# Layer-0 PSUM scheduling reworked: quads issued even pairs first, the waits between layer 0 and the x1 adds recounted, prologue reordered

A Trainium2 kernel in raw Bass, reviewed for correctness before it was run.

## The reference

~~~python
import numpy as np
import jax
import jax.numpy as jnp
def _softmax(x, axis=-1):
    return jax.nn.softmax(x, axis=axis)
def _gelu(x):
    return jax.nn.gelu(x, approximate=True)
def _silu(x):
    return jax.nn.silu(x)
def _sigmoid(x):
    return jax.nn.sigmoid(x)
def _layernorm(x, axis=-1, eps=1e-05):
    m = jnp.mean(x, axis=axis, keepdims=True)
    v = jnp.var(x, axis=axis, keepdims=True)
    return (x - m) / jnp.sqrt(v + eps)
def _scatter_add(tgt, idx, src, axis=0):
    return tgt.at[idx].add(src)
def _segment_sum(src, seg, n):
    return jax.ops.segment_sum(src, seg, n)
kernel_name = 'mk_cond_resid_d2_seqx_r4_0cd306'
def setup_inputs(seed: int=0):
    np.random.seed(seed)
    _w = jnp.asarray
    def _rec_inputs():
        import jax
        import jax.numpy as jnp
        _rk = jax.random.key(seed)
        x = -0.000125 + 0.9999 * jax.random.normal(jax.random.fold_in(_rk, 1), (128, 64, 512), jnp.float32)
        _lenS = 64 - jax.random.randint(jax.random.fold_in(_rk, 7), (128,), 0, max(1, 64 // 4) + 1, jnp.int32)
        _lenS2 = 64 - jax.random.randint(jax.random.fold_in(_rk, 8), (128,), 0, max(1, 64 // 4) + 1, jnp.int32)
        itok_B_0_7 = jax.random.randint(jax.random.fold_in(_rk, 11), (128,), 0, 8, jnp.int32)
        fside_8xS_0 = -0.00162727 + 0.0609077 * jax.random.normal(jax.random.fold_in(_rk, 12), (8, 64), jnp.float32)
        itok_B_0_6 = jax.random.randint(jax.random.fold_in(_rk, 13), (128,), 0, 7, jnp.int32)
        return (x, itok_B_0_7, fside_8xS_0, itok_B_0_6)
    x, itok_B_0_7, fside_8xS_0, itok_B_0_6 = _rec_inputs()
    def _L0_cond_setup():
        import jax, jax.numpy as jnp
        import numpy as np
        B, C, T = (64, 64, 512)
        D, N = (64, 8)
        key = jax.random.key(seed)
        k_x, k_s, k_w, k_b = jax.random.split(key, 4)
        scale = 1.0 / np.sqrt(C)
        x = jax.random.normal(k_x, (B, C, T), dtype=jnp.float32)
        subjects = jax.random.randint(k_s, (B,), 0, N, dtype=jnp.int64)
        weights = jax.random.normal(k_w, (N, C, D), dtype=jnp.float32) * scale
        bias = jax.random.normal(k_b, (N, D), dtype=jnp.float32) * scale
        return {'x': x, 'subjects': subjects, 'weights': weights, 'bias': bias}
    _L0_cond_all = _L0_cond_setup()
    _L0_cond_in = {k: v for k, v in _L0_cond_all.items() if k in ('weights',)}
    del _L0_cond_all
    def _L1_cond_setup():
        import jax, jax.numpy as jnp
        import numpy as np
        B, T, D_IN, D_OUT = (16, 512, 512, 512)
        N_ADAPTERS, RANK = (8, 16)
        key = jax.random.key(seed)
        k_x, k_w, k_a, k_b, k_s, k_idx = jax.random.split(key, 6)
        x = jax.random.normal(k_x, (B, T, D_IN), dtype=jnp.float32)
        W = jax.random.normal(k_w, (D_OUT, D_IN), dtype=jnp.float32) * (1.0 / np.sqrt(D_IN))
        A = jax.random.normal(k_a, (N_ADAPTERS, RANK, D_IN), dtype=jnp.float32) * 0.02
        Bm = jax.random.normal(k_b, (N_ADAPTERS, D_OUT, RANK), dtype=jnp.float32) * 0.02
        scalings = jnp.ones((N_ADAPTERS,), dtype=jnp.float32)
        adapter_idx = jax.random.randint(k_idx, (B,), 0, N_ADAPTERS, dtype=jnp.int32)
        return {'x': x, 'W': W, 'A': A, 'Bm': Bm, 'scalings': scalings, 'adapter_idx': adapter_idx}
    _L1_cond_all = _L1_cond_setup()
    _L1_cond_in = {k: v for k, v in _L1_cond_all.items() if k in ('W', 'A', 'Bm', 'scalings')}
    del _L1_cond_all
    return {'x': x, 'itok_B_0_7': itok_B_0_7, 'fside_8xS_0': fside_8xS_0, 'itok_B_0_6': itok_B_0_6, 'L0_cond_weights': _L0_cond_in['weights'], 'L1_cond_W': _L1_cond_in['W'], 'L1_cond_A': _L1_cond_in['A'], 'L1_cond_Bm': _L1_cond_in['Bm'], 'L1_cond_scalings': _L1_cond_in['scalings']}
def reference(x, itok_B_0_7, fside_8xS_0, itok_B_0_6, L0_cond_weights, L1_cond_W, L1_cond_A, L1_cond_Bm, L1_cond_scalings):
    import jax
    import jax.numpy as jnp
    def _L0_cond_ref(x, subjects, weights, bias):
        import jax, jax.numpy as jnp
        import numpy as np
        B, C, T = (64, 64, 512)
        D, N = (64, 8)
        w = weights[subjects]
        b = bias[subjects]
        out = jnp.einsum('bct,bcd->bdt', x, w)
        out = out + b[:, :, None]
        return out
    def _L1_cond_ref(x, W, A, Bm, scalings, adapter_idx):
        import jax, jax.numpy as jnp
        import numpy as np
        B, T, D_IN, D_OUT = (16, 512, 512, 512)
        N_ADAPTERS, RANK = (8, 16)
        H = jnp.einsum('btd,od->bto', x, W)
        A_b = A[adapter_idx]
        B_b = Bm[adapter_idx]
        s_b = scalings[adapter_idx]
        xa = jnp.einsum('btd,brd->btr', x, A_b)
        delta = jnp.einsum('btr,bor->bto', xa, B_b)
        delta = jax.lax.stop_gradient(delta * s_b[:, None, None])
        return H + delta
    x = x + _L0_cond_ref(x, itok_B_0_7, L0_cond_weights, fside_8xS_0)
    x = x + _L1_cond_ref(x, L1_cond_W, L1_cond_A, L1_cond_Bm, L1_cond_scalings, itok_B_0_6)
    return x
_drawn_inputs = setup_inputs
def setup_inputs(seed=0):
    import zlib
    import numpy as np
    out = dict(_drawn_inputs(seed))
    spreads = {'L1_cond_scalings': (1.0, 0.2)}
    factors = {}
    for name, (base, spread) in spreads.items():
        noise = np.random.default_rng([zlib.crc32(name.encode()), seed]).standard_normal(out[name].shape)
        drawn = base * np.exp(spread * noise) if base else spread * noise
        out[name] = jnp.asarray(drawn.astype(out[name].dtype))
    for name, factor in factors.items():
        out[name] = (out[name] * factor).astype(out[name].dtype)
    return out
~~~

## The kernel before

This version failed with a data race:

~~~text
PsumBankConflict: PSUM bank conflict (core 0): PE WRITE(ps) and the earlier DVE READ(ps) both use PSUM bank 0, partitions 0-31, and nothing orders them: the earlier instruction is DVE instruction #42 and engine PE is only synchronized with DVE instructions through #40. Two engines may not access one 2048-byte PSUM bank within the same 32-partition quadrant at the same time, reads included and whether or not their bytes overlap (here partitions 0-127 on DVE and 0-63 on PE): the bank is one single-ported RAM per partition and the hardware does not arbitrate. On trn2 the NEFF runs to completion and NRT reports TRAINIUM_NC_ERROR_TYPE_PSUM_COLLISION (NRT_EXEC_COMPLETED_WITH_ERR, code 1004), a colliding read can return corrupted data and a colliding Activation or DVE write is mostly dropped; measured for every pairing of a PE write, an Activation read or write and a DVE read or write in one block, clean across quadrants and across banks. Order the two with a semaphore wait, or put them on different banks. (neuron-cc's scheduler fences such pairs, in a pass concourse does not run; Tile serializes the accesses to each PSUM bank.)
Prior Instruction I-1846 : DVE TensorTensor wait:S[l0_done]>=1 out=[dt.float32@x1_set:[[1024, 128], [1, 512]]] in=[dt.float32@ps_set:[[4096, 128], [64, 4], [512, 2], [1, 64]], dt.float32@bias_pair_set:[[512, 128], [0, 4], [1, 128]]] op=AluOpType.add  update:S[x1_ready]++1
[cut]
~~~

~~~python
from contextlib import ExitStack
import concourse.bass as bass
from concourse import mybir
F32 = mybir.dt.float32
F32R = mybir.dt.float32r
BF16 = mybir.dt.bfloat16
I32 = mybir.dt.int32
ALU = mybir.AluOpType
ACT = mybir.ActivationFunctionType
AX_X = mybir.AxisListType.X
ds = bass.ds
def cond_residual_layers(nc, x, subject, bias, adapter, w, W, A, Bm, scal, out):
    B, C, T = x.shape
    S = w.shape[0]
    K, R, _ = A.shape
    P = 128
    TC = T // P
    G = 4
    GR = G * R
    assert 2 * C == P and T % P == 0 and T * 4 == 2048 and GR <= 64 and K == S == 8
    PAIRS = B // 2
    MIXED = K // 2
    XR = 4
    OR = 4
    AHEAD = 7
    L0_QUAD = 4
    HELD = 4
    W_BATCH, W_AHEAD, W_SUBJECT, W_PLACE = 0, 2, 4, 6
    HEAD = 4
    BODY = 8
    BODIES = 6
    TAIL = HEAD + BODY * BODIES
    assert PAIRS == 64 and BODIES == K - 2 and TAIL % 4 == 0 and TAIL <= PAIRS - MIXED
    with ExitStack() as ctx:
        def sb(name, shape, dt=F32):
            return ctx.enter_context(nc.sbuf_tensor(name, shape, dt))
        def sem(name):
            return ctx.enter_context(nc.semaphore(name))
        m_hi = sb("m_hi", [P, K * TC * T], F32R)
        m_lo = sb("m_lo", [P, K * TC * T], F32R)
        wt = sb("wt", [P, TC, T])
        b_parts = sb("b_parts", [P, T], F32R)
        a_f = sb("a_f", [GR, T])
        a_parts = sb("a_parts", [P, T], F32R)
        b_nat = sb("b_nat", [P, K, TC * R])
        b_dup = sb("b_dup", [P, TC, P // R, R])
        x_ring = sb("x_ring", [P, XR, T])
        o_ring = sb("o_ring", [P, OR, T])
        w_nat = o_ring
        p_all = sb("p_all", [P, S, C])
        bias_all = sb("bias_all", [P, S, C])
        p_pair = sb("p_pair", [P, XR, C])
        bias_pair = sb("bias_pair", [P, XR, P])
        x1 = sb("x1", [P, 2, TC, P])
        x1_hi = sb("x1_hi", [P, HELD, TC, P], F32R)
        x1_lo = sb("x1_lo", [P, HELD, TC, P], F32R)
        m_f = sb("m_f", [P, 2, T])
        ident = sb("ident", [P, P])
        before = sb("before", [P, P])
        ones = sb("ones", [P, P])
        before_b = sb("before_b", [P, P], BF16)
        ones_b = sb("ones_b", [P, P], BF16)
        ident_b = sb("ident_b", [P, P], BF16)
        ident_halves = sb("ident_halves", [P, C])
        scal_all = sb("scal_all", [P, K])
        neg = sb("neg", [P, 2])
        iota_i = sb("iota_i", [P, B], I32)
        iota = sb("iota", [P, B])
        pid_i = sb("pid_i", [P, 1], I32)
        ids_i = sb("ids_i", [P, 2], I32)
        ids = sb("ids", [P, 2])
        vals = sb("vals", [P, 3], BF16)
        onehot = sb("onehot", [P, K], BF16)
        cnt_i = sb("cnt_i", [P, 2, K], I32)
        even_odd = sb("even_odd", [P, 2, K])
        key = sb("key", [P, K])
        prec = sb("prec", [P, K, K])
        prec_n = sb("prec_n", [P, 2, K, K])
        at_place = sb("at_place", [P, K, K])
        start = sb("start", [P, 2, K])
        last = sb("last", [P, K])
        quant = sb("quant", [P, 3, K])
        quant_b = sb("quant_b", [P, 3])
        small = sb("small", [P, 2])
        place = sb("place", [P, B], BF16)
        table = sb("table", [1, PAIRS * 8], I32)
        order = sb("order", [1, K], I32)
        order_f = sb("order_f", [1, K])
        ps = ctx.enter_context(nc.psum_tensor("ps", [P, 8, 512], F32))
        b_turned_at = ps[:, 4, :].rearrange("p (c n) -> p n c", c=TC)
        def l0_out(u):
            cols = TC * C * (u // 2 % 2)
            return ps[:, 6 * (u % 2):6 * (u % 2) + 2, cols:cols + TC * C]
        ids_in = sem("ids_in")
        subject_in = sem("subject_in")
        w_in = [sem(f"w_in{c}") for c in range(TC)]
        w0_in = sem("w0_in")
        bias_in = sem("bias_in")
        bnat_in = sem("bnat_in")
        scal_in = sem("scal_in")
        consts = sem("consts")
        consts_b = sem("consts_b")
        p_ready = sem("p_ready")
        dve_step = sem("dve_step")
        oh_ready = sem("oh_ready")
        counted = sem("counted")
        place_ready = sem("place_ready")
        batches_tabled = sem("batches_tabled")
        others_tabled = sem("others_tabled")
        order_ready = sem("order_ready")
        batches_ready = sem("batches_ready")
        others_ready = sem("others_ready")
        wt_turned = sem("wt_turned")
        wt_copied = sem("wt_copied")
        b_nat_ready = sem("b_nat_ready")
        b_dupped = sem("b_dupped")
        b_turned = sem("b_turned")
        b_rounded = sem("b_rounded")
        b_ready = sem("b_ready")
        warmed = sem("warmed")
        a_in = sem("a_in")
        a_rounded = sem("a_rounded")
        a_ready = sem("a_ready")
        m_summed = sem("m_summed")
        m_added = sem("m_added")
        m_hi_ready = sem("m_hi_ready")
        m_ready = sem("m_ready")
        x_in = [sem(f"x_in{i}") for i in range(XR)]
        pair_ready = sem("pair_ready")
        l0_done = sem("l0_done")
        x1_ready = sem("x1_ready")
        x1_hi_ready = sem("x1_hi_ready")
        x1_lo_ready = sem("x1_lo_ready")
        l1_done = sem("l1_done")
        out_ready = sem("out_ready")
        out_odd_ready = sem("out_odd_ready")
        even_out = [sem(f"even_out{i}") for i in range(OR)]
        odd_out = [sem(f"odd_out{i}") for i in range(OR)]
        def at_least(eng, s, v):
            if not isinstance(v, int) or v > 0:
                eng.wait_ge(s, v)
        def pairs(eng, step, head=HEAD):
            for j in range(head):
                step(j, j, None)
            with eng.Fori(0, BODIES) as n:
                for u in range(BODY):
                    step(n * BODY + (head + u), (head + u) % 8, n)
            for j in range(head + BODY * BODIES, PAIRS):
                step(j, j % 8, None)
        def tiles_of(j, u, n):
            if n is not None:
                return {5: [(n + 2, 0)], 7: [(n + 2, 1)], 1: [(n + 2, 2)], 3: [(n + 2, 3)]}.get(u, [])
            return {1: [(1, 0)], 2: [(1, 1)], 3: [(1, 2), (1, 3)]}.get(j, [])
        def split_at(j, u, n):
            if n is not None:
                return {4: [(n + 1, 3)], 6: [(n + 2, 0)], 0: [(n + 2, 1)], 2: [(n + 2, 2)]}.get(u, [])
            return {2: [(1, 0)], 3: [(1, 1)], TAIL: [(K - 1, 3)]}.get(j, [])
        def makes_parts(j, u, n):
            if n is None:
                return 1 if j == 0 else None
            return n + 2 if u == HEAD else None
        def n_of_mixed(j):
            return j - (PAIRS - MIXED) if isinstance(j, int) and j >= PAIRS - MIXED else None
        def words(eng, regs, where, most):
            eng.load(regs, where)
            return [eng.snap(r, min_val=0, max_val=most) for r in regs]
        def after(j, u, each):
            return j * (each // XR) + (each - each // XR * (u % XR))
        block = ctx.enter_context(nc.Block())
        @block.sync
        def _(sp):
            with nc.allow_non_contiguous_dma(reason="indices, one per partition"):
                sp.dma_start(ids_i[:, 0:1], adapter.rearrange("(b a) -> b a", a=1)).then_inc(ids_in, 16)
            sp.dma_start(b_nat[:], Bm.rearrange("k (p c) r -> p k (c r)", c=TC)).then_inc(bnat_in, 16)
            for half in range(2):
                sp.dma_start(p_all[C * half:C * half + C], w.rearrange("s c d -> c s d")).then_inc(w0_in, 16)
            def load_w(c):
                cols = slice(c * P, c * P + P)
                sp.dma_start(w_nat[:, :, cols], W[:, cols].rearrange("(o p) t -> p o t", p=P)).then_inc(w_in[c], 16)
            load_w(0)
            load_w(1)
            regs = [sp.alloc_register(f"sp_word{i}") for i in range(4)]
            def load_a(i):
                k, = words(sp, regs[:1], order[0:1, ds(i, 1)], K - 1)
                at_least(sp, a_ready, i)
                sp.dma_start(a_f[:], A[ds(k, 1)].to_broadcast([G, R, T])).then_inc(a_in, 16)
            def load_x(j, slot, b):
                at_least(sp, l0_done, j - XR + 1)
                for half in range(2):
                    sp.dma_start(x_ring[C * half:C * half + C, slot, :], x[ds(b[half], 1)]
                                 .rearrange("b c t -> (b c) t")).then_inc(x_in[slot], 16)
            sp.wait_ge(order_ready, 1)
            load_a(0)
            load_w(2)
            sp.dma_start(bias_all[:], bias.rearrange("s d -> (s d)").rearrange("(a n) -> a n", a=1)
                         .to_broadcast([P, S * C]).rearrange("p (s d) -> p s d", s=S)).then_inc(bias_in, 16)
            load_w(3)
            sp.wait_ge(batches_ready, 1)
            for j in range(XR):
                load_x(j, j, words(sp, regs[:2], table[0:1, j * 8:j * 8 + 2], B - 1))
            load_a(1)
            for j in range(XR, AHEAD):
                load_x(j, j % XR, words(sp, regs[:2], table[0:1, j * 8:j * 8 + 2], B - 1))
            def step(j, u, n):
                if n is not None and u == HEAD - 1:
                    load_a(n + 2)
                more = not isinstance(j, int) or j + AHEAD < PAIRS
                b = words(sp, regs[:4 if more else 1], table[0:1, ds(j * 8, 4 if more else 1)], B - 1)
                if more:
                    load_x(j + AHEAD, (u + AHEAD) % XR, b[W_AHEAD:W_AHEAD + 2])
                sp.wait_ge(out_ready, j + 1)
                sp.dma_start(out[ds(b[0], 1)].rearrange("b c t -> (b c) t"),
                             o_ring[0:C, u % OR, :]).then_inc(even_out[u % OR], 16)
            pairs(sp, step, HEAD - 1)
            for slot in range(OR):
                sp.wait_ge(even_out[slot], 16 * (PAIRS // OR))
                sp.wait_ge(odd_out[slot], 16 * (PAIRS // OR))
        @block.gpsimd
        def _(pool):
            nc.gpsimd.iota(iota_i[:], [[1, B]], base=0, channel_multiplier=0).then_inc(consts, 1)
            nc.gpsimd.iota(pid_i[:], [[0, 1]], base=0, channel_multiplier=1).then_inc(consts, 1)
            nc.gpsimd.memset(ones[:], 1.0).then_inc(consts, 1)
            nc.gpsimd.memset(ident[:], 0.0).then_inc(consts, 1)
            pool.wait_ge(consts, 4)
            nc.gpsimd.affine_select(out=before[:], in_=ones[:], compare_op=ALU.is_gt, fill=0.0, base=0,
                                    pattern=[[1, P]], channel_multiplier=-1).then_inc(consts, 1)
            nc.gpsimd.affine_select(out=ident[:], in_=ident[:], compare_op=ALU.not_equal, fill=1.0, base=0,
                                    pattern=[[-1, P]], channel_multiplier=1).then_inc(consts, 1)
            nc.gpsimd.memset(neg[:], 0.0).then_inc(consts, 1)
            pool.wait_ge(consts, 7)
            nc.gpsimd.affine_select(out=neg[:, 0:1], in_=neg[:, 0:1], compare_op=ALU.is_gt, fill=-1.0,
                                    base=2 * R, pattern=[[0, 1]], channel_multiplier=-1).then_inc(consts, 1)
            nc.gpsimd.affine_select(out=neg[:, 1:2], in_=neg[:, 1:2], compare_op=ALU.is_gt, fill=-1.0,
                                    base=R, pattern=[[0, 1]], channel_multiplier=-1).then_inc(consts, 1)
            pool.wait_ge(consts, 9)
            nc.gpsimd.affine_select(out=neg[:, 1:2], in_=neg[:, 1:2], compare_op=ALU.is_gt, fill=0.0,
                                    base=2 * R, pattern=[[0, 1]], channel_multiplier=-1).then_inc(consts, 1)
            pool.wait_ge(consts, 10)
            nc.gpsimd.affine_select(out=neg[:, 1:2], in_=neg[:, 1:2], compare_op=ALU.is_gt, fill=-1.0,
                                    base=3 * R, pattern=[[0, 1]], channel_multiplier=-1).then_inc(consts, 1)
            nc.gpsimd.memset(b_dup[:], 0.0).then_inc(consts, 1)
            pool.wait_ge(consts, 12)
            nc.gpsimd.memset(a_parts[GR:P, :].bitcast(F32), 0.0).then_inc(consts, 1)
            pool.wait_ge(consts, 13)
            pool.wait_ge(bnat_in, 16)
            pool.wait_ge(scal_in, 16)
            nc.gpsimd.tensor_tensor(b_nat[:], b_nat[:], scal_all[:].unsqueeze(2).to_broadcast([P, K, TC * R]),
                                    ALU.mult).then_inc(b_nat_ready, 1)
            pool.wait_ge(b_nat_ready, 1)
            regs = [pool.alloc_register(f"pool_word{i}") for i in range(2)]
            def dup_b(i):
                k, = words(pool, regs[:1], order[0:1, ds(i, 1)], K - 1)
                at_least(pool, b_turned, i)
                nc.gpsimd.tensor_copy(b_dup[:, :, 0:G, :], b_nat[:, ds(k, 1), :].rearrange("p k (c r) -> p (k c) r", c=TC)
                                      .unsqueeze(2).to_broadcast([P, TC, G, R])).then_inc(b_dupped, 1)
            pool.wait_ge(order_ready, 1)
            dup_b(0)
            pool.wait_ge(w0_in, 32)
            pool.wait_ge(consts_b, 4)
            nc.gpsimd.tensor_tensor(p_all[:], p_all[:], ident_halves[:].unsqueeze(1).to_broadcast([P, S, C]),
                                    ALU.add).then_inc(p_ready, 1)
            pool.wait_ge(b_dupped, 1)
            pool.wait_ge(p_ready, 1)
            pool.wait_ge(others_ready, 2)
            def step(j, u, n):
                place_at = n + 2 if n is not None and u == HEAD else 1 if n is None and j == 1 else None
                if place_at is not None:
                    dup_b(place_at)
                    pool.wait_ge(b_dupped, place_at + 1)
                slot = u % XR
                at_least(pool, x1_ready, j - XR + 1)
                s = words(pool, regs, table[0:1, ds(j * 8 + W_SUBJECT, 2)], S - 1)
                def place_p(half):
                    rows = slice(C * half, C * half + C)
                    nc.gpsimd.tensor_copy(p_pair[rows, slot, :], p_all[rows, ds(s[half], 1), :]
                                          .rearrange("p s d -> p (s d)")).then_inc(pair_ready, 1)
                at_least(pool, pair_ready, j * 4)
                place_p(1)
                pool.wait_ge(pair_ready, j * 4 + 1)
                place_p(0)
                if isinstance(j, int) and j == 0:
                    pool.wait_ge(bias_in, 16)
                for half in range(2):
                    nc.gpsimd.tensor_copy(bias_pair[:, slot, C * half:C * half + C], bias_all[:, ds(s[half], 1), :]
                                          .rearrange("p s d -> p (s d)")).then_inc(pair_ready, 1)
            pairs(pool, step)
        @block.vector
        def _(dve):
            steps = [0]
            def did(ins):
                steps[0] += 1
                ins.then_inc(dve_step, 1)
                return steps[0]
            def need(number):
                dve.wait_ge(dve_step, number)
            def tt(o, a, b, op):
                return did(nc.vector.tensor_tensor(o, a, b, op))
            counts, earlier = ps[:, 0, 0:K], ps[:, 0, K:2 * K]
            over_k = [P, K, K]
            dve.wait_ge(consts, 2)
            iota_done = did(nc.vector.tensor_copy(iota[:], iota_i[:]))
            dve.wait_ge(consts, 6)
            nc.vector.tensor_copy(ones_b[:], ones[:]).then_inc(consts_b, 1)
            nc.vector.tensor_copy(before_b[:], before[:]).then_inc(consts_b, 1)
            nc.vector.tensor_copy(ident_b[:], ident[:]).then_inc(consts_b, 1)
            nc.vector.tensor_tensor(ident_halves[:], ident[:, 0:C], ident[:, C:2 * C], ALU.add).then_inc(consts_b, 1)
            dve.wait_ge(ids_in, 16)
            need(did(nc.vector.tensor_copy(ids[:, 0:1], ids_i[:, 0:1])))
            nc.vector.tensor_scalar(onehot[:], iota[:, 0:K], ids[:, 0:1], None, ALU.is_equal).then_inc(oh_ready, 1)
            dve.wait_ge(counted, 1)
            key_done = did(nc.vector.scalar_tensor_tensor(out=key[:], in0=counts, scalar=float(K), in1=iota[:, 0:K],
                                                          op0=ALU.mult, op1=ALU.subtract))
            cnt_done = did(nc.vector.tensor_copy(cnt_i[:, 0], counts))
            need(key_done)
            prec_done = tt(prec[:], key[:].unsqueeze(1).to_broadcast(over_k), key[:].unsqueeze(2).to_broadcast(over_k),
                           ALU.is_gt)
            need(cnt_done)
            odd_done = did(nc.vector.tensor_scalar(cnt_i[:, 1], cnt_i[:, 0], 1, None, ALU.bitwise_and))
            need(prec_done)
            place_of_done = did(nc.vector.tensor_reduce(quant[:, 1, :], prec[:], AX_X, ALU.add))
            need(odd_done)
            did(nc.vector.tensor_copy(even_odd[:, 1], cnt_i[:, 1]))
            even_done = tt(even_odd[:, 0], counts, cnt_i[:, 1], ALU.subtract)
            need(place_of_done)
            at_done = tt(at_place[:], quant[:, 1, :].unsqueeze(1).to_broadcast(over_k),
                         iota[:, 0:K].unsqueeze(2).to_broadcast(over_k), ALU.is_equal)
            need(even_done)
            prec_n_done = [tt(prec_n[:, h], prec[:], even_odd[:, h].unsqueeze(1).to_broadcast(over_k), ALU.mult)
                           for h in range(2)][-1]
            need(at_done)
            at_done = tt(at_place[:], at_place[:], iota[:, 0:K].unsqueeze(1).to_broadcast(over_k), ALU.mult)
            need(prec_n_done)
            start_done = did(nc.vector.tensor_reduce(start[:].rearrange("p h k -> p (h k)"),
                                                     prec_n[:].rearrange("p h k m -> p (h k) m"), AX_X, ALU.add))
            need(at_done)
            order_done = did(nc.vector.tensor_reduce(order_f[:], at_place[0:1], AX_X, ALU.add))
            need(start_done)
            tt(quant[:, 0, :], start[:, 0], earlier, ALU.add)
            left_done = tt(start[:, 1], start[:, 1], start[:, 0], ALU.subtract)
            need(order_done)
            nc.vector.tensor_copy(order[:], order_f[:]).then_inc(order_ready, 1)
            whole_done = did(nc.vector.tensor_reduce(small[:, 0:1], even_odd[:, 0], AX_X, ALU.add))
            last_done = tt(last[:], even_odd[:, 0], earlier, ALU.is_equal)
            did(nc.vector.tensor_copy(vals[:, 0:1], pid_i[:]))
            need(whole_done)
            need(did(nc.vector.scalar_tensor_tensor(out=start[:, 1], in0=start[:, 1], scalar=small[:, 0:1],
                                                    in1=even_odd[:, 0], op0=ALU.add, op1=ALU.subtract)))
            need(tt(quant[:, 2, :], last[:], start[:, 1], ALU.mult))
            need(tt(quant[:], quant[:], onehot[:].unsqueeze(1).to_broadcast([P, 3, K]), ALU.mult))
            dve.wait_ge(subject_in, 16)
            did(nc.vector.tensor_copy(vals[:, 1:2], ids_i[:, 1:2]))
            need(did(nc.vector.tensor_reduce(quant_b[:], quant[:], AX_X, ALU.add)))
            did(nc.vector.tensor_copy(vals[:, 2:3], quant_b[:, 1:2]))
            nc.vector.tensor_scalar(place[:], iota[:], quant_b[:, 2:3], quant_b[:, 0:1],
                                    ALU.subtract, ALU.is_equal).then_inc(place_ready, 1)
            dve.wait_ge(batches_tabled, 1)
            rows_of = table[:].rearrange("a (j e) -> a j e", e=8)
            batches = ps[0:1, 1, 0:B].rearrange("a (j h) -> a j h", h=2)
            did(nc.vector.tensor_copy(rows_of[:, :, W_BATCH:W_BATCH + 2], batches))
            need(did(nc.vector.tensor_copy(rows_of[:, 0:PAIRS - AHEAD, W_AHEAD:W_AHEAD + 2], batches[:, AHEAD:, :])))
            nc.vector.memset(small[:, 1:2], 0.0).then_inc(batches_ready, 1)
            def a_split(i):
                dve.wait_ge(a_rounded, i + 1)
                nc.vector.scalar_tensor_tensor(out=a_parts[0:GR, :], in0=a_parts[0:GR, :], scalar=neg[0:GR, 0:1], in1=a_f[:],
                                               op0=ALU.mult, op1=ALU.add).then_inc(a_ready, 1)
            def b_split(i):
                dve.wait_ge(b_rounded, i + 1)
                nc.vector.scalar_tensor_tensor(out=b_parts[:], in0=b_parts[:], scalar=neg[:, 1:2], in1=b_turned_at,
                                               op0=ALU.mult, op1=ALU.add).then_inc(b_ready, 1)
            def m_add(t, chunk):
                dve.wait_ge(m_summed, t + 1)
                if isinstance(t, int) and t < TC:
                    dve.wait_ge(wt_copied, t + 1)
                at_least(dve, m_ready, t - 1)
                nc.vector.tensor_tensor(m_f[:, chunk % 2], ps[:, 4 + chunk % 2, :], wt[:, chunk, :],
                                        ALU.add).then_inc(m_added, 1)
            def m_split(t, chunk):
                dve.wait_ge(m_hi_ready, t + 1)
                cols = ds(t * T, T) if not isinstance(t, int) else slice(t * T, t * T + T)
                nc.vector.tensor_tensor(m_lo[:, cols], m_f[:, chunk % 2], m_hi[:, cols], ALU.subtract).then_inc(m_ready, 1)
            def x1_add(j, u):
                dve.wait_ge(l0_done, j + 1)
                at_least(dve, x1_lo_ready, j - 1)
                nc.vector.tensor_tensor(x1[:, u % 2].rearrange("p c (h d) -> p c h d", h=2),
                                        l0_out(u).rearrange("p h (c d) -> p c h d", c=TC),
                                        bias_pair[:, u % XR, :].rearrange("p (h d) -> p h d", h=2).unsqueeze(1)
                                        .to_broadcast([P, TC, 2, C]), ALU.add).then_inc(x1_ready, 1)
            def x1_split(j, u):
                dve.wait_ge(x1_hi_ready, j + 1)
                nc.vector.tensor_tensor(x1_lo[:, u % HELD], x1[:, u % 2], x1_hi[:, u % HELD],
                                        ALU.subtract).then_inc(x1_lo_ready, 1)
            dve.wait_ge(consts, 13)
            b_split(0)
            a_split(0)
            m_add(0, 0)
            m_add(1, 1)
            m_split(0, 0)
            x1_add(0, 0)
            m_add(2, 2)
            x1_split(0, 0)
            m_split(1, 1)
            m_add(3, 3)
            m_split(2, 2)
            m_split(3, 3)
            x1_add(1, 1)
            x1_split(1, 1)
            def step(j, u, n):
                if not isinstance(j, int) or j + 2 < PAIRS:
                    x1_add(j + 2, u + 2)
                    x1_split(j + 2, u + 2)
                for place_at, chunk in split_at(j, u, n):
                    m_split(place_at * TC + chunk, chunk)
                if makes_parts(j, u, n) is not None:
                    a_split(makes_parts(j, u, n))
                    b_split(makes_parts(j, u, n))
                for place_at, chunk in tiles_of(j, u, n):
                    m_add(place_at * TC + chunk, chunk)
                if n is None and j == HEAD - 1:
                    m_split(TC + 2, 2)
            pairs(dve, step)
        @block.scalar
        def _(act):
            act.dma_start(scal_all[:], scal.rearrange("(a k) -> a k", a=1).to_broadcast([P, K])).then_inc(scal_in, 16)
            with nc.allow_non_contiguous_dma(reason="indices, one per partition"):
                act.dma_start(ids_i[:, 1:2], subject.rearrange("(b a) -> b a", a=1)).then_inc(subject_in, 16)
            regs = [act.alloc_register(f"act_word{i}") for i in range(3)]
            act.wait_ge(consts, 3)
            nc.scalar.activation(x1[:, 0, 0, 0:1], ones[:, 0:1], ACT.Copy).then_inc(warmed, 1)
            def a_round(i):
                act.wait_ge(a_in, 16 + i * 16)
                at_least(act, m_summed, i * TC)
                nc.scalar.activation(a_parts[0:GR, :], a_f[:], ACT.Copy).then_inc(a_rounded, 1)
            def b_round(i):
                act.wait_ge(b_turned, i + 1)
                at_least(act, m_summed, i * TC)
                nc.scalar.activation(b_parts[:], b_turned_at, ACT.Copy).then_inc(b_rounded, 1)
            def m_round(t, chunk):
                act.wait_ge(m_added, t + 1)
                cols = ds(t * T, T) if not isinstance(t, int) else slice(t * T, t * T + T)
                nc.scalar.activation(m_hi[:, cols], m_f[:, chunk % 2], ACT.Copy).then_inc(m_hi_ready, 1)
            def x1_round(j, u):
                act.wait_ge(x1_ready, j + 1)
                at_least(act, l1_done, j - HELD + 1)
                nc.scalar.activation(x1_hi[:, u % HELD], x1[:, u % 2], ACT.Copy).then_inc(x1_hi_ready, 1)
            def copy_out(j, u, places):
                at_least(act, even_out[u % OR], after(j - OR, u, 16))
                at_least(act, odd_out[u % OR], after(j - OR, u, 16))
                act.wait_ge(l1_done, j + 1)
                if places is None:
                    nc.scalar.activation(o_ring[:, u % OR, :], ps[:, 2 + u % 2, :], ACT.Copy).then_inc(out_ready, 1)
                    return
                nc.scalar.activation(o_ring[0:C, u % OR, :], ps[0:C, 2 + u % 2, :], ACT.Copy).then_inc(out_ready, 1)
                with act.If_ne(regs[1], regs[2]):
                    nc.scalar.activation(o_ring[C:2 * C, u % OR, :], ps[C:2 * C, 4 + u % 2, :],
                                         ACT.Copy).then_inc(out_odd_ready, 1)
                with act.Else():
                    nc.scalar.activation(o_ring[C:2 * C, u % OR, :], ps[C:2 * C, 2 + u % 2, :],
                                         ACT.Copy).then_inc(out_odd_ready, 1)
            def store_odd(j, u, b):
                if n_of_mixed(j) is None:
                    act.wait_ge(out_ready, j + 1)
                else:
                    act.wait_ge(out_odd_ready, n_of_mixed(j) + 1)
                act.dma_start(out[ds(b, 1)].rearrange("b c t -> (b c) t"),
                              o_ring[C:2 * C, u % OR, :]).then_inc(odd_out[u % OR], 16)
            def copy_wt(c):
                act.wait_ge(wt_turned, c + 1)
                nc.scalar.activation(wt[:, c, :], ps[:, 2 + c % 2, :], ACT.Copy).then_inc(wt_copied, 1)
            act.wait_ge(others_tabled, 1)
            rows_of = table[:].rearrange("a (j e) -> a j e", e=8)
            nc.scalar.activation(rows_of[:, :, W_SUBJECT:W_SUBJECT + 2], ps[0:1, 7, B:2 * B]
                                 .rearrange("a (j h) -> a j h", h=2), ACT.Copy).then_inc(others_ready, 1)
            nc.scalar.activation(rows_of[:, :, W_PLACE:W_PLACE + 2], ps[0:1, 7, 2 * B:3 * B]
                                 .rearrange("a (j h) -> a j h", h=2), ACT.Copy).then_inc(others_ready, 1)
            b_round(0)
            a_round(0)
            copy_wt(0)
            copy_wt(1)
            m_round(0, 0)
            copy_wt(2)
            m_round(1, 1)
            copy_wt(3)
            act.wait_ge(warmed, 1)
            x1_round(0, 0)
            m_round(2, 2)
            m_round(3, 3)
            x1_round(1, 1)
            act.wait_ge(batches_ready, 1)
            def step(j, u, n):
                if not isinstance(j, int) or j + 2 < PAIRS:
                    x1_round(j + 2, u + 2)
                if makes_parts(j, u, n) is not None:
                    a_round(makes_parts(j, u, n))
                    b_round(makes_parts(j, u, n))
                b, = words(act, regs[:1], table[0:1, ds(j * 8 + (W_BATCH + 1), 1)], B - 1)
                places = None
                if n_of_mixed(j) is not None:
                    places = words(act, regs[1:3], table[0:1, ds(j * 8 + W_PLACE, 2)], K - 1)
                copy_out(j, u, places)
                for place_at, chunk in tiles_of(j, u, n):
                    m_round(place_at * TC + chunk, chunk)
                store_odd(j, u, b)
            pairs(act, step)
        @block.tensor
        def _(pe):
            pe.wait_ge(consts_b, 3)
            pe.wait_ge(oh_ready, 1)
            nc.tensor.matmul(ps[:, 0, 0:K], ones_b[:], onehot[:], start=True, stop=True)
            nc.tensor.matmul(ps[:, 0, K:2 * K], before_b[:], onehot[:], start=True, stop=True).then_inc(counted, 1)
            def turn_w(c):
                pe.wait_ge(w_in[c], 16)
                at_least(pe, wt_copied, c - 1)
                for o in range(TC):
                    nc.tensor.matmul(ps[:, 2 + c % 2, o * P:o * P + P], w_nat[:, o, c * P:c * P + P], ident[:],
                                     is_transpose=True, start=o == 0, stop=False)
                nc.tensor.matmul(ps[:, 2 + c % 2, c * P:c * P + P], ident_b[:], ident_b[:],
                                 start=False, stop=True).then_inc(wt_turned, 1)
            def turn_b(i):
                pe.wait_ge(b_dupped, i + 1)
                at_least(pe, m_added, i * TC - 1)
                for c in range(TC):
                    mm = nc.tensor.transpose(ps[:, 4, c * P:c * P + P],
                                             b_dup[:, c].rearrange("p g r -> p (g r)"), ident[:])
                mm.then_inc(b_turned, 1)
            pe.wait_ge(place_ready, 1)
            nc.tensor.matmul(ps[0:1, 1, 0:B], vals[:, 0:1], place[:], start=True, stop=True).then_inc(batches_tabled, 1)
            for m in range(1, 3):
                mm = nc.tensor.matmul(ps[0:1, 7, m * B:(m + 1) * B], vals[:, m:m + 1], place[:],
                                      start=True, stop=True)
            mm.then_inc(others_tabled, 1)
            turn_b(0)
            turn_w(0)
            turn_w(1)
            def m_product(t, chunk):
                at_least(pe, m_added, t - 1)
                nc.tensor.matmul(ps[:, 4 + chunk % 2, :], a_parts[:, chunk * P:chunk * P + P], b_parts[:],
                                 start=True, stop=True).then_inc(m_summed, 1)
            def layer0_inputs(j, u):
                slot = u % XR
                pe.wait_ge(x_in[slot], after(j, u, 32))
                pe.wait_ge(pair_ready, j * 4 + 4)
                at_least(pe, x1_ready, j - L0_QUAD + 1)
            def layer0(j, u):
                slot = u % XR
                x1_t = l0_out(u)
                for c in range(TC):
                    for side in range(2):
                        for half in range(2):
                            rows = slice(C * half, C * half + C)
                            at = c * P + side * C
                            mm = nc.tensor.matmul(x1_t[side * C:side * C + C, half, c * C:c * C + C],
                                                  x_ring[rows, slot, at:at + C], p_pair[rows, slot, :],
                                                  start=True, stop=True)
                mm.then_inc(l0_done, 1)
            def l0_at(j, u):
                if isinstance(j, int) and j == 0:
                    return range(2, L0_QUAD)
                if u % L0_QUAD == 2 and (not isinstance(j, int) or j + 2 < PAIRS):
                    return range(2, 2 + L0_QUAD)
                return ()
            def layer1(j, u, k, bank, done=l1_done, tiles_awaited=False):
                pe.wait_ge(x1_lo_ready, j + 1)
                at_least(pe, out_ready, j - 1)
                if n_of_mixed(j) is not None:
                    at_least(pe, out_odd_ready, n_of_mixed(j) - 1)
                for c in range(TC):
                    if tiles_awaited:
                        pe.wait_ge(m_ready, c + 1)
                    for part, m in ((x1_hi, m_hi), (x1_hi, m_lo), (x1_lo, m_hi)):
                        mm = nc.tensor.matmul(ps[:, bank, :], part[:, u % HELD, c, :],
                                              m[:, ds(k * (TC * T) + c * T, T)],
                                              start=(c == 0 and part is x1_hi and m is m_hi),
                                              stop=(c == TC - 1 and part is x1_lo))
                if done is not None:
                    mm.then_inc(done, 1)
            pe.wait_ge(a_ready, 1)
            pe.wait_ge(b_ready, 1)
            m_product(0, 0)
            m_product(1, 1)
            turn_w(2)
            layer0_inputs(0, 0)
            layer0(0, 0)
            turn_w(3)
            m_product(2, 2)
            m_product(3, 3)
            pe.wait_ge(others_ready, 2)
            layer0_inputs(1, 1)
            layer0(1, 1)
            regs = [pe.alloc_register(f"pe_word{i}") for i in range(2)]
            def step(j, u, n):
                mixed = n_of_mixed(j) is not None
                l0_pairs = l0_at(j, u)
                for i in l0_pairs:
                    layer0_inputs(j + i, u + i)
                k = words(pe, regs[:2 if mixed else 1], table[0:1, ds(j * 8 + W_PLACE, 2 if mixed else 1)], K - 1)
                for i in l0_pairs:
                    layer0(j + i, u + i)
                if makes_parts(j, u, n) is not None:
                    turn_b(makes_parts(j, u, n))
                if n is not None and u == HEAD + 1:
                    pe.wait_ge(m_ready, n * TC + 2 * TC)
                if n is None and j == TAIL + 1:
                    pe.wait_ge(m_ready, K * TC)
                if mixed:
                    with pe.If_ne(regs[0], regs[1]):
                        layer1(j, u, k[1], 4 + u % 2, done=None)
                layer1(j, u, k[0], 2 + u % 2, tiles_awaited=n is None and j == 0)
                for place_at, chunk in tiles_of(j, u, n):
                    pe.wait_ge(a_ready, place_at + 1)
                    pe.wait_ge(b_ready, place_at + 1)
                    m_product(place_at * TC + chunk, chunk)
            pairs(pe, step)
_INS = ['x', 'itok_B_0_7', 'fside_8xS_0', 'itok_B_0_6', 'L0_cond_weights', 'L1_cond_W', 'L1_cond_A', 'L1_cond_Bm',
        'L1_cond_scalings']
_OUTS = [((128, 64, 512), 'float32')]
def kernel(**inputs):
    import numpy as _np
    import concourse.bacc as _bacc
    from concourse import mybir as _mybir
    from concourse.bass_utils import run_bass_kernel_spmd as _run
    nc = _bacc.Bacc("TRN2", target_bir_lowering=False, num_devices=1)
    arrays, args = {}, []
    for name in _INS:
        a = _np.ascontiguousarray(inputs[name])
        arrays[f"in_{name}_dram"] = a
        args.append(nc.dram_tensor(f"in_{name}_dram", a.shape, _mybir.dt.from_np(a.dtype), kind="ExternalInput").ap())
    for i, (shape, dtype) in enumerate(_OUTS):
        dt = _mybir.dt.from_np(_np.dtype(dtype))
        args.append(nc.dram_tensor(f"out_{i}_dram", shape, dt, kind="ExternalOutput").ap())
    cond_residual_layers(nc, *args)
    r = _run(nc, [arrays], core_ids=[0])
    return r.results[0]["out_0_dram"]
~~~

## The change

The change removes the PSUM bank conflict between layer-0 matmuls and the vector engine's `x1_add` reads. Each quad of pairs after the first is issued as `(2, 4, 3, 5)`, so the two even pairs that share banks 0 and 1 finish first and the two odd pairs on banks 6 and 7 follow. From pair 4 on, `l0_count` makes `x1_add` wait until both pairs of its bank set are written, and `layer0_inputs` waits until the whole previous quad has been read. The prologue is reordered so that the weight tiles are produced before the first layer-0 products.

~~~diff
--- before.py
+++ after.py
@@ -87,8 +87,12 @@
         order = sb("order", [1, K], I32)
         order_f = sb("order_f", [1, K])
         ps = ctx.enter_context(nc.psum_tensor("ps", [P, 8, 512], F32))
         b_turned_at = ps[:, 4, :].rearrange("p (c n) -> p n c", c=TC)
+        def l0_count(j, u):
+            if isinstance(j, int) and j < L0_QUAD:
+                return j + 1
+            return j - u % L0_QUAD + (2, 4)[u % 2]
         def l0_out(u):
             cols = TC * C * (u // 2 % 2)
             return ps[:, 6 * (u % 2):6 * (u % 2) + 2, cols:cols + TC * C]
         ids_in = sem("ids_in")
@@ -378,9 +382,9 @@
                 dve.wait_ge(m_hi_ready, t + 1)
                 cols = ds(t * T, T) if not isinstance(t, int) else slice(t * T, t * T + T)
                 nc.vector.tensor_tensor(m_lo[:, cols], m_f[:, chunk % 2], m_hi[:, cols], ALU.subtract).then_inc(m_ready, 1)
             def x1_add(j, u):
-                dve.wait_ge(l0_done, j + 1)
+                dve.wait_ge(l0_done, l0_count(j, u))
                 at_least(dve, x1_lo_ready, j - 1)
                 nc.vector.tensor_tensor(x1[:, u % 2].rearrange("p c (h d) -> p c h d", h=2),
                                         l0_out(u).rearrange("p h (c d) -> p c h d", c=TC),
                                         bias_pair[:, u % XR, :].rearrange("p (h d) -> p h d", h=2).unsqueeze(1)
@@ -394,16 +398,16 @@
             a_split(0)
             m_add(0, 0)
             m_add(1, 1)
             m_split(0, 0)
+            m_split(1, 1)
+            m_add(2, 2)
+            m_add(3, 3)
             x1_add(0, 0)
-            m_add(2, 2)
+            m_split(2, 2)
             x1_split(0, 0)
-            m_split(1, 1)
-            m_add(3, 3)
-            m_split(2, 2)
+            x1_add(1, 1)
             m_split(3, 3)
-            x1_add(1, 1)
             x1_split(1, 1)
             def step(j, u, n):
                 if not isinstance(j, int) or j + 2 < PAIRS:
                     x1_add(j + 2, u + 2)
@@ -480,10 +484,10 @@
             copy_wt(2)
             m_round(1, 1)
             copy_wt(3)
             act.wait_ge(warmed, 1)
+            m_round(2, 2)
             x1_round(0, 0)
-            m_round(2, 2)
             m_round(3, 3)
             x1_round(1, 1)
             act.wait_ge(batches_ready, 1)
             def step(j, u, n):
@@ -538,9 +542,9 @@
             def layer0_inputs(j, u):
                 slot = u % XR
                 pe.wait_ge(x_in[slot], after(j, u, 32))
                 pe.wait_ge(pair_ready, j * 4 + 4)
-                at_least(pe, x1_ready, j - L0_QUAD + 1)
+                at_least(pe, x1_ready, j - 1 if isinstance(j, int) and j < L0_QUAD else j - u % L0_QUAD)
             def layer0(j, u):
                 slot = u % XR
                 x1_t = l0_out(u)
                 for c in range(TC):
@@ -555,9 +559,9 @@
             def l0_at(j, u):
                 if isinstance(j, int) and j == 0:
                     return range(2, L0_QUAD)
                 if u % L0_QUAD == 2 and (not isinstance(j, int) or j + 2 < PAIRS):
-                    return range(2, 2 + L0_QUAD)
+                    return (2, 4, 3, 5)
                 return ()
             def layer1(j, u, k, bank, done=l1_done, tiles_awaited=False):
                 pe.wait_ge(x1_lo_ready, j + 1)
                 at_least(pe, out_ready, j - 1)
@@ -577,14 +581,14 @@
             pe.wait_ge(b_ready, 1)
             m_product(0, 0)
             m_product(1, 1)
             turn_w(2)
-            layer0_inputs(0, 0)
-            layer0(0, 0)
             turn_w(3)
             m_product(2, 2)
             m_product(3, 3)
             pe.wait_ge(others_ready, 2)
+            layer0_inputs(0, 0)
+            layer0(0, 0)
             layer0_inputs(1, 1)
             layer0(1, 1)
             regs = [pe.alloc_register(f"pe_word{i}") for i in range(2)]
             def step(j, u, n):
~~~

## The check

The check is the build for the chip, then a run in the instruction-level simulator with its race detector on. The run must end, and the outputs must be finite and agree with the reference within bounds. The ways it can end:

A. it passes
B. a data race: two accesses to the same memory (SBUF, PSUM or DRAM) that nothing orders, a PSUM bank conflict among them
C. a semaphore race: a wait that different increments can meet, or an increment or clear that is not ordered with a wait and can change what the wait sees
D. deadlock or hang: instructions wait on each other for ever, whether the build finds the cycle, the simulator stops, or the run times out
E. NaN or inf turns up in an output or on the way
F. wrong values: finite, but they differ from the reference by more than the check allows
G. a read of memory that was never written or still holds another tile's data, or an access out of bounds
H. the build refuses the kernel: no space, an operand or instruction that the hardware rules do not allow, or a check of the builder such as low-precision accumulation
I. the chip stops the program with an error

## The review, before the run

**PSUM banks 0, 1, 6, 7 (the earlier failure).** `l0_out` puts even pairs on banks 0-1 and odd pairs on banks 6-7, two pairs per bank set in different columns. As the Trainium skill's "PSUM — Partial Sum Buffer" page says, the hazard is per bank and quadrant, so disjoint columns do not help.
- Step 0: `layer0_inputs(2)` and `layer0_inputs(3)` both run before `layer0(2)`, so x1_ready >= 2 holds and `x1_add(0)` and `x1_add(1)` have read.
- Quad 4-7: every input wait is x1_ready >= 4.
- `l0_count` gives 6 for pairs 4 and 6, and 8 for pairs 5 and 7. With issue order 4, 6, 5, 7, l0_done = 6 means both even pairs are written.
- In the loop j and u agree modulo 4, and `x1_add(j + 2, u + 2)` keeps that. These banks are safe.

**Prologue.**
- PE runs m_product 0 and 1, turn_w 2 and 3, m_product 2 and 3, then layer0 0 and 1.
- DVE `m_add(2)` needs m_ready >= 1 and `m_add(3)` needs 2. Both splits now come earlier.
- ACT `m_round` order is still 0, 1, 2, 3, matching m_hi_ready.
- `x1_round(0)` waits for `x1_add(0)`, which waits only for `layer0(0)`. No cycle found.
- Bank 2 is rewritten by `layer1(0)` only after x1_lo_ready >= 1, which follows `copy_wt(3)` through `x1_round(0)`.
- Layer 0 overwrites the count and table banks after DVE's later `a_split`/`b_split` and after `others_ready`.

**p_pair and bias_pair.** GpSimd refills slot j % 4 after x1_ready >= j - 3. `x1_add` still runs in pair order and `x1_add(5)` waits for l0_done >= 8, so pair 9's refill follows `layer0(5)`. Safe.

**x_ring.** This is the other consumer of l0_done, and its wait did not change: `at_least(sp, l0_done, j - XR + 1)`. It assumes that l0_done counts pairs in numeric order. After the new `return (2, 4, 3, 5)`, it does not:

| l0_done | pair just finished |
|---|---|
| 5 | 4 |
| 6 | 6 |
| 7 | 5 |
| 8 | 7 |

The refills of the four slots then work out as follows:
- `load_x(8)` waits for 5. Pair 4 is done, so slot 0 is free.
- `load_x(9)` goes to slot 1 and waits for 9 - 4 + 1 = 6. That proves pairs 4 and 6 are done, but slot 1 holds pair 5, whose matmuls come next on PE.
- `load_x(10)` waits for 7. Pair 6 is done.
- `load_x(11)` waits for 8. All four are done.

`load_x(9)` is issued in SP step 2. The other SP waits by then are order_ready, batches_ready, a_ready and out_ready >= 2, and out_ready >= 2 reaches only as far as `layer1(1)`. PE issues `layer0(5)` in its step 2, after `layer0(6)`. So the DMA writes to `x_ring[..., 1, :]` and the PE reads `x_ring[rows, slot, at:at + C]` of pair 5 have no ordering.

The pattern repeats every quad: `load_x(13)` waits for 10 while pair 9 is the eleventh to finish. Previously `range(2, 2 + L0_QUAD)` made the count right. DMA latency may save the values in practice, but a detector working from waits should report it.

**Semaphore counts.** x_in[1] is not ambiguous. All four `layer0_inputs` waits precede the quad's first matmul, so PE has consumed value 64 before l0_done = 6 lets load 9 increment it again.

**Deadlock.** `x1_add(4)` now needs 6 instead of 5. PE issues all four layer-0 pairs before `layer1(2)`, and their loads 4-7 need at most l0_done = 4. No cycle.

**Numerics, shapes, build.** Layer 0 uses single start/stop matmuls with no accumulation across pairs. Operand shapes are unchanged, and the new wait expressions are affine in j.

**Least trust:** `load_x` against the permuted quad order, first at pair 9 over pair 5. The repair is to make the x_ring wait use the quad-aware count, as `x1_add` does.

Chances: A 6%, B 87%, C 2%, D 2%, E 0.5%, F 1%, G 0.5%, H 0.5%, I 0.5%.

Forecast: B

## The result

The version failed with a data race.

~~~text
RaceCondition: Single-core race (core 0)
WRITE(x_ring) without proper synchronization with prior op READ(x_ring) which is PE instruction #159, but this WRITE is only synchronized with PE instructions through #158. The current op is SDMA packets on HWDGE queue of SP (qSPDynamicHW) engines 0,1,2,3,4,5,6,7,8,9,10,11,12,13,14,15 (#31 on engine 0).
Prior Instruction I-3043 :  PE Matmult out=[dt.float32@ps_set+3072:[[4096, 64], [1, 64]]] in=[dt.float32@p_pair_set+64:[[256, 64], [1, 64]], dt.float32@x_ring_set+512:[[2048, 64], [1, 64]]] start_tensor_calc=True stop_tensor_calc=True tile_size=(64, 64) tile_position=(0, 0) 
Current Instruction I-254 :  SP DMACopy out=[dt.float32@x_ring_set+512:[[2048, 64], [1, 512]], R64[SP_bcreg0_lo:SP_bcreg0_hi]] in=[dt.float32@in_x_dram_set:R[SP_tmp_252][[512, 64], [1, 512]], R64[SP_bcreg0_lo:SP_bcreg0_hi]] queue=qSPDynamicHW mode=Copy oob_is_err=True cce_op=AluOpType.bypass single_packet=False ant_dge_precooked=False  update:S[x_in1]+=16
~~~

## The repair

A later version passed the same check. Against the failing version:

~~~diff
--- before.py
+++ after.py
@@ -189,7 +189,8 @@
                 at_least(sp, a_ready, i)
                 sp.dma_start(a_f[:], A[ds(k, 1)].to_broadcast([G, R, T])).then_inc(a_in, 16)
             def load_x(j, slot, b):
-                at_least(sp, l0_done, j - XR + 1)
+                at_least(sp, l0_done, j - XR + 1 if isinstance(j, int) and j < XR + L0_QUAD
+                         else j - XR - slot + (1, 3, 2, 4)[slot])
                 for half in range(2):
                     sp.dma_start(x_ring[C * half:C * half + C, slot, :], x[ds(b[half], 1)]
                                  .rearrange("b c t -> (b c) t")).then_inc(x_in[slot], 16)
~~~

## Why

The fault lies between two lines. The change made `l0_at` return `(2, 4, 3, 5)`. The sync engine's `load_x` kept `at_least(sp, l0_done, j - XR + 1)`, which treats `l0_done` as if pairs finished in numeric order.

**The arithmetic.** `layer0` adds one to `l0_done` on its last matmul. Pairs 0 to 3 still run in order and take it to 4. At step 2 PE issues pairs 4, 6, 5, 7, so `l0_done` reaches 5, 6, 7 and 8 in that order. `load_x(9)` refills slot 1, which holds pair 5, and waits for 9 - 4 + 1 = 6. A value of 6 means pairs 4 and 6 are done. Pair 5 is the seventh.

**Why nothing else orders them.** `load_x(9)` belongs to SP step 2 and is issued before that step's `sp.wait_ge(out_ready, j + 1)`. The previous step's wait, `out_ready` >= 2, reaches PE only as far as `layer1(1)`. PE issues that before the quad 4 to 7.

**The message.** The PE matmuls can be counted one by one, with one number each:

| PE work | running total |
|---|---|
| count and table products | 5 |
| `turn_b(0)` | 9 |
| `turn_w(0)`, `turn_w(1)` | 19 |
| `m_product` 0, 1 | 21 |
| `turn_w(2)`, `turn_w(3)` | 31 |
| `m_product` 2, 3 | 33 |
| `layer0` 0, 1 | 65 |
| step 0: `layer0` 2, 3 | 97 |
| step 0: `turn_b(1)` | 101 |
| step 0: `layer1(0)` | 113 |
| step 1: `layer1(1)` | 125 |
| step 1: one `m_product` | 126 |
| step 2: `layer0(4)` | 142 |
| step 2: `layer0(6)` | 158 |

So #158 is the last matmul of pair 6, which brings `l0_done` to 6. #159 is the first matmul of pair 5. The operands agree: `x_ring_set+512` is slot 1, `p_pair_set+64` is slot 1 and `ps_set+3072` is bank 6, column 0. The DMA writes `x_ring_set+512` over 64 partitions, which is the first half of the refill of slot 1.

The same pattern follows from the code in every later quad whose slots are refilled: `load_x(13)` waits for 10 while pair 9 is the eleventh to finish. The message printed shows only the first of these.

**The repair.** The one changed line computes the count from the finishing place within the quad. From load 8 on, `j - XR - slot` is the first pair of the quad being replaced, and `(1, 3, 2, 4)[slot]` is that slot's place in the order 4, 6, 5, 7. Loads 8, 9, 10 and 11 now wait for 5, 7, 6 and 8. Loads 4 to 7 keep `j - XR + 1`, because pairs 0 to 3 are issued in order. This is a cure: the DMA is not issued until the slot's last reader has completed. Load 10 now waits for 6 where it waited for 7, since the old wait on slot 2 was later than needed.

**What has nothing to do with it.** The new `l0_count`, the new wait in `layer0_inputs` and the prologue order on DVE, ACT and PE are untouched by the repair. They came with the change made against the earlier PSUM bank conflict, and the later version passed with them. The runs do not show which of them were needed for that.

## On a chip

It could do harm: no wait holds the DMA back until pair 5 has been read, so rows of pair 9 could replace those of pair 5 while PE still reads them, giving finite wrong outputs for pair 5 with no error, as the code shows. The Trainium skill's "DMA: Bandwidth & Descriptors" page gives an HWDGE first byte of about 0.6 µs, so the remaining matmuls of pair 5 might often win the race. No hardware run is shown, so how often it would corrupt data is not settled.

## The review in hindsight

The review was right, down to the pair, the slot and the count. The deciding step was to ask who else reads `l0_done` once the issue order changed, and to note that `load_x` "is the other consumer of l0_done, and its wait did not change". The table of finishing order then gave "slot 1 holds pair 5, whose matmuls come next on PE", which is the boundary between #158 and #159 in the report. It also closed the other possible ordering by checking that `out_ready` >= 2 reaches only `layer1(1)`.

One small difference is in the proposed repair. The review suggested the quad-aware count "as `x1_add` does". That count waits for both pairs of a bank set, so loads 8 to 11 would wait for 6, 8, 6, 8. By the same arithmetic that is late enough for the `x_ring` slots, and for loads 8 and 9 stricter than the line that passed (not run).

## What to carry to other kernels

A semaphore that counts completions carries an order as well as a number. When the order in which work is issued changes, list every wait on that semaphore on every engine and recompute which item each value proves finished. Here the wait on `l0_done` in `x1_add` was rewritten for the new order and the other one, guarding a ring refill on another engine, was not. A table of count against item finished, over one period of the permutation, set beside the slot each wait frees, exposes the slot that is released too early here.
